# A change to a kernel

A Trainium2 kernel in raw Bass for eight cores. Each change is traced through the code before it is run; then its result is given, and at the end why.

## The inputs

From the reference program:

~~~python
kernel_name = 'mk_audio_tower_d1_tok_audfeat1024_r4_edd173'
~~~

The reference program's inputs, by name, type and shape, before any split over the cores:

~~~text
x: float32 [128, 250, 256]
L0_tok_w: float32 [256, 256]
L0_attn_time_maa_x: float32 [256]
L0_attn_time_maa_wkvrg: float32 [5, 256]
L0_attn_tm_w1: float32 [256, 160]
L0_attn_tm_w2: float32 [5, 32, 256]
L0_attn_time_decay: float32 [256]
L0_attn_td_w1: float32 [256, 64]
L0_attn_td_w2: float32 [64, 256]
L0_attn_time_faaaa: float32 [16, 16]
L0_attn_Wr: float32 [256, 256]
L0_attn_Wk: float32 [256, 256]
L0_attn_Wv: float32 [256, 256]
L0_attn_Wg: float32 [256, 256]
L0_attn_Wo: float32 [256, 256]
L0_attn_ln_w: float32 [256]
L0_attn_ln_b: float32 [256]
L0_ffn_combine_weights: float32 [2048, 8]
L0_ffn_top_idx: int32 [512, 8]
L0_ffn_W1: float32 [8, 256, 1024]
L0_ffn_b1: float32 [8, 1024]
L0_ffn_W2: float32 [8, 1024, 256]
L0_ffn_b2: float32 [8, 256]
~~~

## The kernel

This version passes the check below. Parts that the changes do not touch are left out, as marked.

~~~python
from contextlib import ExitStack
import concourse.bass as bass
from concourse import mybir
F32 = mybir.dt.float32
I32 = mybir.dt.int32
BF16 = mybir.dt.bfloat16
ALU = mybir.AluOpType
ACT = mybir.ActivationFunctionType
AX_X = mybir.AxisListType.X
P = 128
C = 256
NC = C // P
T = 125
B = 128
NCORES = 8
BL = B // NCORES
EPS = 1e-5
SIZES = (4, 4, 4, 4)
NG = len(SIZES)
assert sum(SIZES) == BL
STARTS = tuple(sum(SIZES[:g]) * T for g in range(NG))
GB = max(SIZES)
GT = GB * T
K = 16
HEADS = P // K
LORA = 32
NMIX = 5
DW = 64
UNITS = NC * K
BATCH = 4
BATCHES = UNITS // BATCH
QUAD = 32
VREP_RING, RING, RS_RING = 6, 4, 10
PADS, MADE = 3, 6
E, CAP, FF, NTOK = 8, 512, 1024, 2048
NF = FF // P
TPE = CAP // P
HALVES = 2
NH = NF // HALVES
W_RING = 2 * HALVES
EARLY = 5
MOE = "moe"
MSEQ = -(-NTOK // T)
MFULL = MSEQ // NCORES
MT = MFULL * T + NTOK - (MSEQ - 1) * T
MTILES = -(-MT // P)
PLACES = 104
PASSES = -(-MT // PLACES)
assert PLACES <= P
assert MSEQ == NCORES * MFULL + 1 and MT <= STARTS[NG - 2]
COL = {"maa_x": 0, "maa": NC, "decay": NC * 6, "u": NC * 7, "ln_w": NC * 8, "ln_b": NC * 9}
NPAR = NC * 10
AHEAD_SLOT = {"tok0": 0, "tok1": 1, "mean": 4, "var": 7}
AHEAD_STEP = {"gate": 3, "cent": 5, "xn": 9, "sx": 10, "xxx": 11}
DIFF_STEP = 26
FRONT_SLOT = {"m": 12, "m4": 13, "td": 20, "ww0": 23, "ww1": 23, "v0": 18, "v1": 19, "k0": 21, "k1": 22, "r0": 24, "r1": 25,
              **{f"delta{f}{c}": (17, 16, 15, 20, 23)[f] for f in range(NMIX) for c in range(NC)}}
ADD_TURN = {2: 1, 1: 2, 3: 3, 4: 4}
MIX_PART = {2: 0, 1: 1, 0: 2, 3: 0, 4: 1}
MIX_AFTER = {3: "v1", 4: "k1"}
LOAD_STEP = 10
GATE_SLOT = {"g0": 1, "g1": 2}
RUK_SLOT = {"ruk0": 3, "ruk1": 8}
TABLE_SLOTS = {**{(n, u): name for n in range(NG) for u, name in ((7, "exp"), (12, "tanh"), (22, "exp"), (31, "tanh"))},
               (NG - 1, 4): "gelu", (NG - 1, 8): "exp", (NG - 1, 12): "gelu", (NG - 1, 28): "gelu",
               (NG, 4): "gelu", (NG, 9): "exp", (NG, 11): "gelu", (NG, 27): "exp", (NG, 29): "gelu", (NG + 1, 8): "exp"}
SCAN_SLOT = {"var0": 27}
TAIL_SLOT = {"var1": 9, "out0": 18, "out1": 20}
TAKE_0, TAKE_1 = 23, 7
YLAG = 5
FRONT_BANKS, TAIL_BANKS = 4, 1
NORM_WALK = 2
NORM_SLOT = {"mean": 22, "var": 25, "turn0": 28, "turn1": 29, "turn2": 30}
EXPERT_AT = [(n * UNITS + u) for n, u in ((NG - 1, 4), (NG - 1, 13), (NG - 1, 19), (NG, 4), (NG, 11), (NG, 16), (NG, 21), (NG, 26))]
PICK_LAG, GATHER_LAG, HALF_LAG, OUT_LAG = -4, -2, 2, 4
LISTS_SLOT, SPREAD_SLOT = 4, 0
SCATTER_SLOT = {6: (0, 1), 10: (2, 3, 4), 14: (5, 6, 7)}
LAST_WALK = NG + 1
def walks():
    def at(g):
        return g if 0 <= g < NG else None
    return [(at(s + 1), at(s + 1), at(s), at(s - 1)) for s in range(-1, NG + 1)]
def due(n, u, lag):
    return [e for e in range(E) if EXPERT_AT[e] + lag == n * UNITS + u]
def pe_uses(kind):
    uses = []
    for n, (ahead, front, scan, tail) in enumerate(walks()):
        stages = {"front": [(front, FRONT_SLOT), (ahead, AHEAD_SLOT), (scan, GATE_SLOT)],
                  "tail": [(tail, TAIL_SLOT), (scan, RUK_SLOT), (scan, SCAN_SLOT)]}[kind]
        uses += ((n, slot, order, use, g) for order, (g, slots) in enumerate(stages) if g is not None
                       for use, slot in slots.items())
        if kind == "front" and n == NORM_WALK:
            uses += [(n, slot, 3, use, MOE) for use, slot in NORM_SLOT.items()]
    if kind == "front":
        for e in range(PASSES * E):
            for order, (use, lag) in enumerate((("gather", GATHER_LAG), ("h0_", 0), ("h1_", HALF_LAG), ("o", OUT_LAG))):
                if e < E:
                    uses.append((*divmod(EXPERT_AT[e] + lag, UNITS), 4 + order, f"{use}{e}", MOE))
                else:
                    uses.append((len(walks()), e, 4 + order, f"{use}{e}", MOE))
    uses.sort()
    return [(n, slot, use, g) for n, slot, _, use, g in uses]
FRONT_TURN = {(use, g): n for n, (_, _, use, g) in enumerate(pe_uses("front"))}
TAIL_TURN = {(use, g): n for n, (_, _, use, g) in enumerate(pe_uses("tail"))}
def value_of(u):
    return u % BATCH * (K // BATCH) + u % K // BATCH
def lora_rows(f):
    first = f * LORA if f < NMIX - 1 else (f - 1) * LORA
    return slice(first, first + LORA)
def wait(eng, sem, value):
    if value > 0:
        eng.wait_ge(sem, value)
def tower(nc, d):
    with ExitStack() as ctx:
        def sb(name, shape, dt=F32):
            return ctx.enter_context(nc.sbuf_tensor(name, shape, dt))
        def ps(name):
            return ctx.enter_context(nc.psum_tensor(name, [P, 512], F32))
        def sem(name):
            return ctx.enter_context(nc.semaphore(name))
        w_tok, w_r, w_k, w_v, w_g, w_o = (sb(n, [P, NC, C]) for n in ("w_tok", "w_r", "w_k", "w_v", "w_g", "w_o"))
        tm_w1 = sb("tm_w1", [P, NC, NMIX * LORA])
        tm_w2 = sb("tm_w2", [P, NMIX, C])
        td_w1 = sb("td_w1", [P, NC, P])
        td_w2 = sb("td_w2", [P, C])
        head_u = sb("head_u", [P, NC, P])
        head_mean = sb("head_mean", [P, P])
        head_to_value = sb("head_to_value", [P, P])
        value_sum = sb("value_sum", [P, K // BATCH, QUAD])
        w_v_sum = sb("w_v_sum", [P, NC * NC, HEADS])
        mean_w = sb("mean_w", [P, P])
        eps4 = sb("eps4", [P, 1])
        eps1 = sb("eps1", [P, 1])
        ahead_buf = sb("ahead_buf", [P, 4 * NC * GT])
        def ahead_part(first, chunks):
            return ahead_buf[:, first * GT:(first + chunks) * GT].rearrange("p (c n) -> p c n", n=GT)
        x_in = ahead_part(0, 2 * NC)
        diff, h2 = x_in[:, 0:NC], x_in[:, NC:2 * NC]
        th = cent = ahead_part(2 * NC, NC)
        sq_xxx = ahead_part(3 * NC, NC)
        h_res = sb("h_res", [P, 3, NC, GT])
        rstd = sb("rstd", [P, GT])
        xn = sb("xn", [P, NC, GB, T + 1])
        sx = sb("sx", [P, NC, GT])
        m_buf = sb("m_buf", [P, 3 * GT])
        m_a, m_b, td_h = (m_buf[:, n * GT:(n + 1) * GT] for n in range(3))
        mixed = sb("mixed", [P, 3, NC, GT])
        rk = m_buf[:, 0:NC * GT].rearrange("p (c n) -> p c n", n=GT)
        w_s = sb("w_s", [P, NC, GB, T])
        k_s = sb("k_s", [P, NC, GT])
        r_s = sb("r_s", [P, 2, NC, GB, T])
        v_f = sb("v_f", [P, NC, GT])
        gate = sb("gate", [P, 2, NC, GT])
        y_now = sb("y_now", [P, NC, GT])
        vrep = sb("vrep", [P, VREP_RING, GT])
        kv = sb("kv", [P, GT])
        state = sb("state", [P, RING, GT + 1])
        rs = sb("rs", [P, RS_RING, GT])
        y = sb("y", [P, NC, GT])
        y_sq = sb("y_sq", [P, NC, GT])
        params = sb("params", [P, NPAR])
        ident = sb("ident", [P, P])
        slots = sb("slots", [P, P])
        slot_col = sb("slot_col", [P, 1])
        b1 = sb("b1", [P, E, NF])
        b2 = sb("b2", [E, C])
        h_moe = sb("h_moe", [P, NC, MT])
        idx = sb("idx", [P, E * TPE], I32)
        idx_f = sb("idx_f", [P, E * TPE])
        row_of = sb("row_of", [P, E, E], BF16)
        pos8 = sb("pos8", [E, MT])
        scale8 = sb("scale8", [E, MT])
        pos_t = sb("pos_t", [P, MTILES, E])
        most8 = sb("most8", [E, 1])
        most = sb("most", [1, 1])
        overflow = sb("overflow", [1, 1], I32)
        x_rows = sb("x_rows", [P, MTILES, C])
        weights = sb("weights", [P, W_RING, 2 * NC * FF // HALVES])
        hid = sb("hid", [P, NF, PLACES])
        x_got = sb("x_got", [P, 2, NC * PLACES])
        pick = sb("pick", [P, 2, MTILES, PLACES])
        o_rows = sb("o_rows", [P, E, C])
        flat_weights = weights[:].rearrange("p s n -> p (s n)")
        same = flat_weights[:, 0:E * TPE * MT // 2].bitcast(BF16).rearrange("p (t n) -> p t n", n=MT)
        flat_gate = gate[:].rearrange("p a c n -> p (a c n)")
        ids = flat_gate[:, 0:MT]
        own_w, present, places, ones8 = (flat_gate[0:E, (n + 1) * MT:(n + 2) * MT] for n in range(4))
        moe_cent, moe_sq, moe_xn = (weights[:, W_RING - 1, n * NC * MT:(n + 1) * NC * MT]
                                    .rearrange("p (c n) -> p c n", n=MT) for n in range(3))
        W_PART = NC * FF // HALVES
        w1 = weights[:, :, 0:W_PART].rearrange("p s (c f) -> p s c f", c=NC)
        w2 = weights[:, :, W_PART:2 * W_PART].rearrange("p s (n c) -> p s n c", c=C)
        flat_xn, flat_sx = xn[:].rearrange("p c b t -> p (c b t)"), sx[:].rearrange("p c n -> p (c n)")
        wide = [(ahead_buf, n * 2 * MT) for n in range(E - 2)] + [(flat_xn, 0), (flat_sx, 0)]
        scale_wide = [part[:, at:at + MT] for part, at in wide]
        pos_wide = [part[:, at + MT:at + 2 * MT] for part, at in wide]
        spread = mixed[:].rearrange("p f c n -> p (f c n)")[:, 0:E * MT].rearrange("p (e n) -> p e n", n=MT)
        front_bank = [ps(f"front{n}") for n in range(FRONT_BANKS)]
        tail_bank = [ps(f"tail{n}") for n in range(TAIL_BANKS)]
        y_ps = ps("y_ps")
        w_ps = ps("w_ps")
        k_ps = ps("k_ps")
        sum_banks = (w_ps, k_ps)
        params_ready = sem("params_ready")
        lists_ready = sem("lists_ready")
        biases_ready = sem("biases_ready")
        picks_made = sem("picks_made")
        same_ready = sem("same_ready")
        counted = sem("counted")
        count_step = sem("count_step")
        pos_ready = sem("pos_ready")
        turned = sem("turned")
        turned_read = sem("turned_read")
        flag_ready = sem("flag_ready")
        moe_squared = sem("moe_squared")
        moe_rstd_ready = sem("moe_rstd_ready")
        moe_xn_ready = sem("moe_xn_ready")
        w_loaded = [sem(f"w_loaded{n}") for n in range(W_RING)]
        pick_ready = sem("pick_ready")
        rows_zeroed = sem("rows_zeroed")
        lists_wide = [sem(f"lists_wide{n}") for n in range(E)]
        spread_made = sem("spread_made")
        outputs_padded = sem("outputs_padded")
        scattered = sem("scattered")
        places_moved = sem("places_moved")
        moe_summed = sem("moe_summed")
        moe_stored = sem("moe_stored")
        tok_ready = sem("tok_ready")
        small_ready = sem("small_ready")
        big_ready = sem("big_ready")
        zeroed = sem("zeroed")
        made = sem("made")
        w_v_summed = sem("w_v_summed")
        w_v_ready = sem("w_v_ready")
        front_filled = [sem(f"front_filled{n}") for n in range(FRONT_BANKS)]
        front_read = [sem(f"front_read{n}") for n in range(FRONT_BANKS)]
        tail_filled = [sem(f"tail_filled{n}") for n in range(TAIL_BANKS)]
        tail_read = [sem(f"tail_read{n}") for n in range(TAIL_BANKS)]
        x_loaded = sem("x_loaded")
        diff_ready = sem("diff_ready")
        gated = sem("gated")
        h_ready = sem("h_ready")
        res_ready = sem("res_ready")
        squared = sem("squared")
        rstd_ready = sem("rstd_ready")
        xn_ready = sem("xn_ready")
        sx_ready = sem("sx_ready")
# ... lines 248 to 269 left out
        def place(use, g):
            if (use, g) in FRONT_TURN:
                turn, n = divmod(FRONT_TURN[use, g], FRONT_BANKS)
                return front_bank[n], turn, front_filled[n], front_read[n]
            turn, n = divmod(TAIL_TURN[use, g], TAIL_BANKS)
            return tail_bank[n], turn, tail_filled[n], tail_read[n]
        def bank_of(use, g):
            return place(use, g)[0]
        def read_sem(use, g):
            return place(use, g)[3]
        def free(eng, use, g):
            _, turn, _, read = place(use, g)
            wait(eng, read, turn)
        def filled(eng, use, g):
            _, turn, fill, _ = place(use, g)
            wait(eng, fill, turn + 1)
        def was_read(eng, use, g):
            _, turn, _, read = place(use, g)
            wait(eng, read, turn + 1)
        def cols(g):
            return MT if g == MOE else SIZES[g] * T
        def by_seq(ap):
            return ap.rearrange("p (b t) -> p b t", t=T)
        def moe_cols(g):
            return min(max(MT - STARTS[g], 0), cols(g))
        def stores(count):
            return sum(moe_cols(g) < cols(g) for g in range(max(count, 0)))
        def rows_of(j):
            return min(P, MT - j * P)
        def load_unit(eng, unit):
            e, half = divmod(unit, HALVES)
            for part in range(2):
                eng.dma_start(weights[:, unit % W_RING, part * W_PART:(part + 1) * W_PART],
                              d["W"][e % E, half, :, part * W_PART:(part + 1) * W_PART]) \
                    .then_inc(w_loaded[unit % W_RING], 16)
        def load_lists(eng, e):
            for to, source in ((scale_wide, scale8), (pos_wide, pos8)):
                eng.dma_start(to[e % E], source[e % E:e % E + 1, :].unsqueeze(1).to_broadcast([1, P, MT])) \
                    .then_inc(lists_wide[e % E], 16)
        def if_overflow(engine):
            engine.wait_ge(flag_ready, 1)
            return engine.If(engine.value_load(overflow[0:1, 0:1], min_val=0, max_val=1) > 0)
        block = ctx.enter_context(nc.Block())
        def each_slot(eng_slot):
            for n, stages in enumerate(walks()):
                for u in range(UNITS):
                    eng_slot(n, u, *stages)
        def load_x(eng, g):
            eng.dma_start(x_in[:, :, 0:cols(g)], x_dram[:, :, STARTS[g]:STARTS[g] + cols(g)]).then_inc(x_loaded, 16)
        def load_square(eng, tile, name, done):
            eng.dma_start(tile[:], d[name].rearrange("(c p) n -> p c n", p=P)).then_inc(done, 16)
        SMALL = 1 + NMIX + 2 + 4
        def x_f(f):
            return mixed[:, MIX_PART[f]]
        def make_diff(engine, g):
            engine.tensor_tensor(diff[:, :, 0:cols(g)], x_in[:, 0:NC, 0:cols(g)], x_in[:, NC:2 * NC, 0:cols(g)],
                                 ALU.subtract).then_inc(diff_ready, 1)
        def make_sx(engine, g):
            for c in range(NC):
                last = engine.tensor_tensor(by_seq(sx[:, c, 0:cols(g)]), xn[:, c, 0:SIZES[g], 0:T],
                                            xn[:, c, 0:SIZES[g], 1:T + 1], ALU.subtract)
            last.then_inc(sx_ready, 1)
# ... lines 332 to 350 left out
            def spread_values(u, g):
                c, v = u // K, value_of(u)
                if u % K == 0:
                    sp.wait_ge(v_stored[g % 2][c], 16 * (g // 2 + 1))
                wait(sp, kv_ready, g * UNITS + u - VREP_RING + 1)
                rows = d["v_rows"][g % 2, c, v * HEADS:(v + 1) * HEADS, 0:cols(g)]
                at = (g * UNITS + u) % VREP_RING
                sp.dma_start(vrep[:, at, 0:cols(g)], rows.unsqueeze(0).to_broadcast([K, HEADS, cols(g)])) \
                    .then_inc(vrep_loaded[at], 16)
# ... lines 360 to 381 left out
        def _(pe):
            pe.wait_ge(made, MADE)
            pe.wait_ge(tok_ready, 16)
            def dense(use, g, weights, moving):
                bank, _, fill, _ = place(use, g)
                free(pe, use, g)
                for i in range(NC):
                    last = nc.tensor.matmul(bank[:, 0:cols(g)], weights(i), moving(i)[:, 0:cols(g)],
                                            start=(i == 0), stop=(i == NC - 1))
                last.then_inc(fill, 1)
            def single(use, g, weights, moving):
                bank, _, fill, _ = place(use, g)
                free(pe, use, g)
                nc.tensor.matmul(bank[:, 0:cols(g)], weights, moving[:, 0:cols(g)], start=True, stop=True) \
                    .then_inc(fill, 1)
            def choose_rows():
                pe.wait_ge(picks_made, E + 1)
                for t in range(E * TPE):
                    if t % TPE == 0:
                        pe.wait_ge(same_ready, t // TPE + 1)
                    last = nc.tensor.matmul(y_ps[0:E, 0:MT], row_of[:, t // TPE, :], same[:, t, :],
                                            start=(t == 0), stop=(t == E * TPE - 1))
                last.then_inc(counted, 1)
            def turn_places():
                pe.wait_ge(pos_ready, 1)
                for j in range(MTILES):
                    rows = slice(j * P, j * P + rows_of(j))
                    nc.tensor.transpose(y_ps[0:rows_of(j), j * E:(j + 1) * E], pos8[:, rows], ident[0:E, 0:E])
                at = MTILES * E
                nc.tensor.transpose(y_ps[0:1, at:at + E], most8[:], ident[0:E, 0:E]).then_inc(turned, 1)
# ... lines 412 to 414 left out
                    for group in range(NG):
                        if moe_cols(group):
                            was_read(pe, "out0", group)
                            was_read(pe, "out1", group)
                    dense(use, g, lambda i: mean_w[:], lambda i: h_moe[:, i, :])
                elif use == "var":
                    pe.wait_ge(moe_squared, 1)
                    dense(use, g, lambda i: mean_w[:], lambda i: moe_sq[:, i, :])
                else:
                    j = int(use[-1])
                    pe.wait_ge(moe_xn_ready, 1)
                    free(pe, use, g)
                    for i in range(NC):
                        last = nc.tensor.transpose(bank[0:rows_of(j), i * P:(i + 1) * P],
                                                   moe_xn[:, i, j * P:j * P + rows_of(j)], ident[:])
                    last.then_inc(fill, 1)
            def gather(e):
                pe.wait_ge(pick_ready, e + 1)
                if e == 0:
                    for j in range(MTILES):
                        was_read(pe, f"turn{j}", MOE)
                bank, _, fill, _ = place(f"gather{e}", MOE)
                free(pe, f"gather{e}", MOE)
                for i in range(NC):
                    for j in range(MTILES):
                        last = nc.tensor.matmul(bank[:, i * PLACES:(i + 1) * PLACES], x_rows[:, j, i * P:(i + 1) * P],
                                                pick[:, e % 2, j, :], start=(j == 0), stop=(j == MTILES - 1))
                last.then_inc(fill, 1)
            def first_layer(e, half):
                unit, use = e * HALVES + half, f"h{half}_{e}"
                pe.wait_ge(w_loaded[unit % W_RING], 32 * (unit // W_RING + 1))
                was_read(pe, f"gather{e}", MOE)
                bank, _, fill, _ = place(use, MOE)
                free(pe, use, MOE)
                for n in range(NH):
                    for i in range(NC):
                        last = nc.tensor.matmul(bank[:, n * PLACES:(n + 1) * PLACES],
                                                w1[:, unit % W_RING, i, n * P:(n + 1) * P],
                                                x_got[:, e % 2, i * PLACES:(i + 1) * PLACES],
                                                start=(i == 0), stop=(i == NC - 1))
                last.then_inc(fill, 1)
            def second_layer(e):
                bank, _, fill, _ = place(f"o{e}", MOE)
                free(pe, f"o{e}", MOE)
                for n in range(NF):
                    if n % NH == 0:
                        was_read(pe, f"h{n // NH}_{e}", MOE)
                    unit = e * HALVES + n // NH
                    last = nc.tensor.matmul(bank[0:PLACES, 0:C], hid[:, n, :], w2[:, unit % W_RING, n % NH, :],
                                            start=(n == 0), stop=(n == NF - 1))
                last.then_inc(fill, 1)
            def scatter(e):
                if e == 0:
                    pe.wait_ge(biases_ready, 16 * 4)
                    pe.wait_ge(scanned, NG * UNITS)
                    for c in range(NC):
                        nc.tensor.matmul(sum_banks[c][:, 0:MT], b2[:, c * P:(c + 1) * P], scale8[:], start=True,
                                         stop=False, skip_group_check=True)
                was_read(pe, f"o{e}", MOE)
                pe.wait_ge(spread_made, e + 1)
                for c in range(NC):
                    last = nc.tensor.matmul(sum_banks[c][:, 0:MT], o_rows[:, e % E, c * P:(c + 1) * P],
                                            spread[:, e % E], start=False, stop=True, skip_group_check=True)
                last.then_inc(scattered, 1)
            def moe_use(use):
                if use in NORM_SLOT:
                    norm_use(use, MOE)
                elif use.startswith("gather"):
                    gather(int(use[6:]))
                elif use.startswith("h"):
                    first_layer(int(use[3:]), int(use[1]))
                else:
                    second_layer(int(use[1:]))
            def front_use(use, g):
                chunk = int(use[-1]) if use[-1].isdigit() else 0
                out = slice(chunk * P, (chunk + 1) * P)
                if use in ("tok0", "tok1"):
                    wait(pe, diff_ready, g + 1)
                    dense(use, g, lambda i: w_tok[:, i, out], lambda i: diff[:, i, :])
                elif use == "mean":
                    wait(pe, h_ready, g + 1)
                    dense(use, g, lambda i: mean_w[:], lambda i: h2[:, i, :])
                elif use == "var":
                    wait(pe, squared, g + 1)
                    dense(use, g, lambda i: mean_w[:], lambda i: sq_xxx[:, i, :])
                elif use in ("m", "m4"):
                    if g == 0 and use == "m":
                        pe.wait_ge(small_ready, 16 * SMALL)
                    wait(pe, xxx_ready, (g + 1) * NC)
                    first = 0 if use == "m" else LORA
                    dense(use, g, lambda i: tm_w1[:, i, first:first + P], lambda i: sq_xxx[:, i, :])
                elif use.startswith("delta"):
                    f = int(use[-2])
                    was_read(pe, "m" if f < NMIX - 1 else "m4", g)
                    single(use, g, tm_w2[:, f, out], m_a if f < NMIX - 1 else m_b)
                elif use == "td":
                    wait(pe, xw_ready, g + 1)
                    dense(use, g, lambda i: td_w1[:, i, :], lambda i: x_f(0)[:, i, :])
                elif use in ("ww0", "ww1"):
                    was_read(pe, "td", g)
                    single(use, g, td_w2[:, out], td_h)
                else:
                    f, weight = {"k": (1, w_k), "v": (2, w_v), "r": (3, w_r), "g": (4, w_g)}[use[0]]
                    wait(pe, xf_ready, g * (NMIX - 1) + ADD_TURN[f])
                    if g == 0:
                        pe.wait_ge(big_ready, 16 * 4)
                        if use[0] == "v":
                            pe.wait_ge(w_v_ready, 1)
                    dense(use, g, lambda i: weight[:, i, out], lambda i: x_f(f)[:, i, :])
            def tail_use(use, g):
                c = int(use[-1])
                if use in ("ruk0", "ruk1"):
                    was_read(pe, f"r{c}", g)
                    single(use, g, head_u[:, c, :], rk[:, c, :])
                elif use in ("var0", "var1"):
                    wait(pe, y_squared, g * NC + c + 1)
                    single(use, g, head_mean[:], y_sq[:, c, :])
                else:
                    wait(pe, z_ready, g * NC + NC)
                    dense(use, g, lambda i: w_o[:, i, c * P:(c + 1) * P], lambda i: y[:, i, :])
            def sum_keys(b, g):
                c, j = divmod(b, K // BATCH)
                wait(pe, rs_ready, g * UNITS + (b + 1) * BATCH)
                if j == 0:
                    wait(pe, y_read, g * NC + c)
                for q in range(BATCH):
                    u = b * BATCH + q
                    last = nc.tensor.matmul(y_ps[q * QUAD:(q + 1) * QUAD, 0:cols(g)], value_sum[:, j, :],
                                            rs[:, (g * UNITS + u) % RS_RING, 0:cols(g)], start=(j == 0),
                                            stop=(j == K // BATCH - 1))
                last.then_inc(y_part, 1)
            uses = [(n, slot, use, g, kind, f) for kind, f in (("front", front_use), ("tail", tail_use))
                    for n, slot, use, g in pe_uses(kind)]
            def slot(n, u, ahead, front, scan, tail):
                if n == 0 and u == AHEAD_SLOT["var"] + 1:
                    choose_rows()
                if n == 0 and u == FRONT_SLOT["m4"] + 1:
                    turn_places()
                b, off = divmod(u - YLAG, BATCH)
                if off == BATCH - 1:
                    if b >= 0 and scan is not None:
                        sum_keys(b, scan)
                    if b < 0 and tail is not None:
                        sum_keys(BATCHES + b, tail)
                for walk, at, use, g, kind, emit in uses:
                    if (walk, at) == (n, u):
                        if g == MOE:
                            moe_use(use)
                        else:
                            emit(use, g)
                if n == LAST_WALK:
                    for e in SCATTER_SLOT.get(u, ()):
                        scatter(e)
            each_slot(slot)
            with if_overflow(nc.tensor):
                for e in range(E, PASSES * E):
                    gather(e)
                    for half in range(HALVES):
                        first_layer(e, half)
                    second_layer(e)
                    scatter(e)
        @block.vector
        def _(dve):
            nc.vector.memset(tm_w2[:], 0.0).then_inc(zeroed, 1)
            nc.vector.memset(td_w1[:], 0.0).then_inc(zeroed, 1)
            nc.vector.memset(td_w2[:], 0.0).then_inc(zeroed, 1)
            nc.vector.memset(mean_w[:], 1.0 / C).then_inc(made, 1)
            nc.vector.memset(eps4[:], 4 * EPS).then_inc(made, 1)
            nc.vector.memset(eps1[:], EPS).then_inc(made, 1)
            nc.vector.memset(w_s[:, :, :, 0:1], 0.0)
            nc.vector.memset(r_s[:, :, :, :, 0:1], 0.0).then_inc(made, 1)
            nc.vector.memset(state[:, :, 0:1], 0.0).then_inc(made, 1)
            nc.vector.memset(xn[:, :, :, 0:1], 0.0).then_inc(made, 1)
            def set_up():
                dve.wait_ge(small_ready, 16 * SMALL)
                dve.wait_ge(params_ready, 16)
                for c in range(NC):
                    u_col = params[:, COL["u"] + c:COL["u"] + c + 1]
                    nc.vector.tensor_scalar(head_u[:, c, :], head_to_value[:], u_col, None, ALU.mult)
                nc.vector.tensor_scalar(head_mean[:], head_mean[:], 1.0 / K, None, ALU.mult)
                by_head = w_v[:].rearrange("p i (o v h) -> p (i o) h v", o=NC, h=HEADS)
                nc.vector.tensor_reduce(w_v_sum[:], by_head, AX_X, ALU.add).then_inc(w_v_summed, 1)
                dve.wait_ge(w_v_summed, 1)
                for n in range(NC * NC):
                    total = w_v_sum[:, n].unsqueeze(2).to_broadcast([P, HEADS, K])
                    last = nc.vector.scalar_tensor_tensor(by_head[:, n], total, -1.0 / K, by_head[:, n], ALU.mult,
                                                          ALU.add)
                last.then_inc(w_v_ready, 1)
            def compare_lists(first, last_expert):
                if first == 0:
                    dve.wait_ge(lists_ready, 16 * 4)
                    nc.vector.tensor_copy(idx_f[:], idx[:]).then_inc(count_step, 1)
                    dve.wait_ge(count_step, 1)
                for t in range(first * TPE, last_expert * TPE):
                    last = nc.vector.tensor_scalar(same[:, t, :], ids, idx_f[:, t:t + 1], None, ALU.is_equal)
                    if t % TPE == TPE - 1:
                        last.then_inc(same_ready, 1)
            def place_rows():
                dve.wait_ge(counted, 1)
                count = y_ps[0:E, 0:MT]
                nc.vector.memset(o_rows[P - QUAD:, :, :], 0.0).then_inc(outputs_padded, 1)
                nc.vector.memset(ones8, 1.0).then_inc(count_step, 1)
                nc.vector.tensor_tensor(scale8[:], count, own_w, ALU.mult).then_inc(count_step, 1)
                nc.vector.tensor_scalar(present, count, 1.0, None, ALU.min).then_inc(count_step, 1)
                dve.wait_ge(count_step, 4)
                nc.vector.tensor_tensor_scan(places, ones8, present, 0.0, ALU.mult, ALU.add).then_inc(count_step, 1)
                dve.wait_ge(count_step, 5)
                nc.vector.tensor_tensor(places, places, present, ALU.mult).then_inc(count_step, 1)
                dve.wait_ge(count_step, 6)
                nc.vector.tensor_reduce(most8[:], places, AX_X, ALU.max)
                nc.vector.tensor_scalar(pos8[:], places, -1.0, None, ALU.add).then_inc(pos_ready, 1)
            def take_places():
                nc.vector.memset(pos_t[:], -1.0).then_inc(turned_read, 1)
                dve.wait_ge(turned, 1)
                dve.wait_ge(turned_read, 1)
                for j in range(MTILES):
                    rows = rows_of(j)
                    nc.vector.tensor_copy(pos_t[0:rows, j, :], y_ps[0:rows, j * E:(j + 1) * E])
                at = MTILES * E
                nc.vector.tensor_reduce(most[:], y_ps[0:1, at:at + E], AX_X, ALU.max).then_inc(turned_read, 1)
                dve.wait_ge(turned_read, 2)
                nc.vector.tensor_scalar(overflow[:], most[:], float(PLACES), None, ALU.is_gt).then_inc(flag_ready, 1)
            def make_pick(e):
                if e >= 2:
                    filled(dve, f"gather{e - 2}", MOE)
                nc.vector.tensor_tensor(pick[:, e % 2], slots[:, 0:PLACES].unsqueeze(1).to_broadcast([P, MTILES, PLACES]),
                                        pos_t[:, :, e % E:e % E + 1].to_broadcast([P, MTILES, PLACES]),
                                        ALU.is_equal).then_inc(pick_ready, 1)
            def make_spread(e):
                dve.wait_ge(lists_wide[e % E], 32 * (e // E + 1))
                wait(dve, scattered, e - E + 1)
                nc.vector.scalar_tensor_tensor(spread[:, e % E], pos_wide[e % E], slot_col[:],
                                               scale_wide[e % E], ALU.is_equal, ALU.mult) \
                    .then_inc(spread_made, 1)
            def multiply(u, g):
                c = u // K
                if u == 0:
                    was_read(dve, "k0", g)
                    was_read(dve, "k1", g)
                count = g * UNITS + u
                wait(dve, vrep_loaded[count % VREP_RING], 16 * (count // VREP_RING + 1))
                wait(dve, scanned, count)
                if u % K == 0:
                    keys = k_s[:, c, 0:cols(g)]
                else:
                    wait(dve, k_placed, g * NC + c + 1)
                    keys = k_ps[:, 0:cols(g)]
                nc.vector.tensor_tensor(kv[:, 0:cols(g)], vrep[:, count % VREP_RING, 0:cols(g)], keys, ALU.mult) \
                    .then_inc(kv_ready, 1)
            def scan_unit(u, g):
                if u == 0:
                    wait(dve, decay_ready, g * NC + NC)
                wait(dve, kv_ready, g * UNITS + u + 1)
                wait(dve, rs_ready, g * UNITS + u + 1 - RING)
                if u % K == 0:
                    w = w_s[:, u // K, 0:SIZES[g]].rearrange("p b t -> p (b t)")
                else:
                    wait(dve, w_placed, g * NC + u // K + 1)
                    w = w_ps[:, 0:cols(g)]
                nc.vector.tensor_tensor_scan(state[:, u % RING, 1:cols(g) + 1], w,
                                             kv[:, 0:cols(g)],
                                             0.0, ALU.mult, ALU.add).then_inc(scanned, 1)
            def take_y(c, g):
                wait(dve, y_part, g * BATCHES + (c + 1) * (K // BATCH))
                if g > 0:
                    filled(dve, "out1", g - 1)
                nc.vector.tensor_tensor(y[:, c, 0:cols(g)], y_ps[:, 0:cols(g)], y_now[:, c, 0:cols(g)],
                                        ALU.add).then_inc(y_read, 1)
            def slot(n, u, ahead, front, scan, tail):
                if n == 0 and u == 0:
                    dve.wait_ge(x_loaded, 16)
                    make_diff(nc.vector, 0)
                    compare_lists(0, EARLY)
                if n == 0 and u == AHEAD_STEP["cent"] + 1:
                    compare_lists(EARLY, E)
                if n == 0 and u == FRONT_SLOT["m"]:
                    set_up()
                    place_rows()
                if n == 0 and u == FRONT_SLOT["m4"] + 1:
                    take_places()
                if n == NORM_WALK and u == NORM_SLOT["mean"] + 1:
                    filled(dve, "mean", MOE)
                    dve.wait_ge(counted, 1)
                    mean = bank_of("mean", MOE)[:, 0:MT].unsqueeze(1).to_broadcast([P, NC, MT])
                    nc.vector.tensor_tensor(moe_cent, h_moe[:], mean, ALU.subtract).then_inc(read_sem("mean", MOE), 1)
                if n == NORM_WALK and u == NORM_SLOT["var"] + 2:
                    dve.wait_ge(moe_rstd_ready, 1)
                    for i in range(NC):
                        last = nc.vector.tensor_tensor(moe_xn[:, i, :], moe_cent[:, i, :], rstd[:, 0:MT], ALU.mult)
                    last.then_inc(moe_xn_ready, 1)
                if n == 1 and u == 2:
                    dve.wait_ge(biases_ready, 16 * 4)
                for e in due(n, u, PICK_LAG):
                    make_pick(e)
                if n == LAST_WALK and u == SPREAD_SLOT:
                    for e in range(E):
                        make_spread(e)
                if scan is not None:
                    multiply(u, scan)
                    scan_unit(u, scan)
                if scan is not None:
                    for c in range(NC):
                        if u == RUK_SLOT[f"ruk{c}"] + 1:
                            use = f"ruk{c}"
                            filled(dve, use, scan)
                            was_read(dve, f"v{c}", scan)
                            wait(dve, y_read, (scan - 1) * NC + c + 1)
                            nc.vector.tensor_tensor(y_now[:, c, 0:cols(scan)], bank_of(use, scan)[:, 0:cols(scan)],
                                                    v_f[:, c, 0:cols(scan)], ALU.mult) \
                                .then_inc(read_sem(use, scan), 1)
                    if u == TAKE_0:
                        take_y(0, scan)
                if tail is not None:
                    g = tail
                    if u == TAKE_1:
                        take_y(1, g)
                    for c in range(NC):
                        use = f"out{c}"
                        if u == TAIL_SLOT[use] + 1:
                            filled(dve, use, g)
                            wait(dve, res_ready, g + 1)
                            first = moe_cols(g)
                            if first:
                                last = nc.vector.tensor_tensor(
                                    h_moe[:, c, STARTS[g]:STARTS[g] + first], bank_of(use, g)[:, 0:first],
                                    h_res[:, g % 3, c, 0:first], ALU.add)
                            if first < cols(g):
                                last = nc.vector.tensor_tensor(
                                    h_res[:, g % 3, c, first:cols(g)], bank_of(use, g)[:, first:cols(g)],
                                    h_res[:, g % 3, c, first:cols(g)], ALU.add)
                            last.then_inc(read_sem(use, g), 1)
                if front is not None:
                    g = front
                    for f in range(NMIX):
                        if u == FRONT_SLOT[f"delta{f}0"] + 1:
                            for c in range(NC):
                                use = f"delta{f}{c}"
                                maa = params[:, COL["maa"] + f * NC + c:COL["maa"] + f * NC + c + 1]
                                filled(dve, use, g)
                                if f in MIX_AFTER:
                                    filled(dve, MIX_AFTER[f], g)
                                nc.vector.scalar_tensor_tensor(x_f(f)[:, c, 0:cols(g)], bank_of(use, g)[:, 0:cols(g)],
                                                               maa, sx[:, c, 0:cols(g)], ALU.add, ALU.mult) \
                                    .then_inc(read_sem(use, g), 1)
                    for c in range(NC):
                        if u == FRONT_SLOT[f"r{c}"] + 1:
                            use = f"r{c}"
                            wait(dve, r_copied, g * NC + c + 1)
                            was_read(dve, "k1", g)
                            nc.vector.tensor_tensor(rk[:, c, 0:cols(g)], bank_of(use, g)[:, 0:cols(g)],
                                                    k_s[:, c, 0:cols(g)], ALU.mult) \
                                .then_inc(read_sem(use, g), 1)
                if ahead is not None:
                    g = ahead
                    if u == AHEAD_STEP["gate"]:
                        was_read(dve, "tok0", g)
                        was_read(dve, "tok1", g)
                        nc.vector.scalar_tensor_tensor(th[:, :, 0:cols(g)], th[:, :, 0:cols(g)], 1.0,
                                                       diff[:, :, 0:cols(g)], ALU.add, ALU.mult).then_inc(gated, 1)
                        wait(dve, gated, g + 1)
                        nc.vector.scalar_tensor_tensor(h2[:, :, 0:cols(g)], x_in[:, NC:2 * NC, 0:cols(g)], 2.0,
                                                       th[:, :, 0:cols(g)], ALU.mult, ALU.add).then_inc(h_ready, 1)
                    if u == AHEAD_STEP["cent"]:
                        filled(dve, "mean", g)
                        mean = bank_of("mean", g)[:, 0:cols(g)].unsqueeze(1).to_broadcast([P, NC, cols(g)])
                        nc.vector.tensor_tensor(cent[:, :, 0:cols(g)], h2[:, :, 0:cols(g)], mean, ALU.subtract) \
                            .then_inc(read_sem("mean", g), 1)
                    if u == AHEAD_STEP["xn"]:
                        wait(dve, rstd_ready, g + 1)
                        wait(dve, xf_ready, g * (NMIX - 1))
                        for c in range(NC):
                            last = nc.vector.tensor_tensor(xn[:, c, 0:SIZES[g], 1:T + 1], by_seq(cent[:, c, 0:cols(g)]),
                                                           by_seq(rstd[:, 0:cols(g)]), ALU.mult)
                        last.then_inc(xn_ready, 1)
                    if u == AHEAD_STEP["sx"] and g == 0:
                        dve.wait_ge(xn_ready, 1)
                        make_sx(nc.vector, g)
                    if u == AHEAD_STEP["xxx"]:
                        if g == 0:
                            dve.wait_ge(params_ready, 16)
                        wait(dve, sx_ready, g + 1)
                        for c in range(NC):
                            maa_x = params[:, COL["maa_x"] + c:COL["maa_x"] + c + 1]
                            nc.vector.scalar_tensor_tensor(by_seq(sq_xxx[:, c, 0:cols(g)]), by_seq(sx[:, c, 0:cols(g)]),
                                                           maa_x, xn[:, c, 0:SIZES[g], 1:T + 1], ALU.mult, ALU.add) \
                                .then_inc(xxx_ready, 1)
            each_slot(slot)
            with if_overflow(nc.vector):
                for e in range(E, PASSES * E):
                    if e % E == 0:
                        filled(dve, f"gather{e - 1}", MOE)
                        nc.vector.tensor_scalar(pos_t[:], pos_t[:], float(PLACES), None, ALU.subtract) \
                            .then_inc(places_moved, 1)
                        nc.vector.tensor_scalar(slot_col[:], slot_col[:], float(PLACES), None, ALU.add) \
                            .then_inc(places_moved, 1)
                        dve.wait_ge(places_moved, 2 * (e // E))
                    make_pick(e)
                    make_spread(e)
                dve.wait_ge(scattered, PASSES * E)
            dve.wait_ge(scattered, E)
            for c in range(NC):
# ... lines 816 to 825 left out
            def read_state(u, g):
                wait(pool, scanned, g * UNITS + u + 1)
                if u == 0:
                    wait(pool, r_copied, g * NC + NC)
                wait(pool, y_part, (g * UNITS + u - RS_RING) // BATCH + 1)
                r = r_s[:, g % 2, u // K, 0:SIZES[g]].rearrange("p b t -> p (b t)")
                nc.gpsimd.tensor_tensor(rs[:, (g * UNITS + u) % RS_RING, 0:cols(g)], r,
                                        state[:, u % RING, 0:cols(g)], ALU.mult) \
                    .then_inc(rs_ready, 1)
            def normalise(c, g):
                wait(pool, yrstd_ready, g * NC + c + 1)
                nc.gpsimd.tensor_tensor(y[:, c, 0:cols(g)], y[:, c, 0:cols(g)], y_sq[:, c, 0:cols(g)],
                                        ALU.mult).then_inc(yn_ready, 1)
            def apply_gate(c, g):
                wait(pool, affine_ready, g * NC + c + 1)
                was_read(pool, f"g{c}", g)
                nc.gpsimd.tensor_tensor(y[:, c, 0:cols(g)], y[:, c, 0:cols(g)],
                                        gate[:, g % 2, c, 0:cols(g)], ALU.mult).then_inc(z_ready, 1)
# ... lines 844 to 877 left out
        def _(act):
            def tanh_tables():
                nc.scalar.preload_act_table_set("silu_and_others")
# ... lines 881 to 885 left out
            act.dma_start(head_to_value[:], d["head_to_value"]).then_inc(small_ready, 16)
            act.dma_start(value_sum[:], d["value_sum"].rearrange("p (j m) -> p j m", m=QUAD)).then_inc(small_ready, 16)
            load_square(act, w_g, "Wg", big_ready)
            load_square(act, w_o, "Wo", big_ready)
            TABLES = {"tanh": "silu_and_others", "exp": "natural_log_exp_and_others", "gelu": "gelu_apprx_tanh_and_others"}
            act.wait_ge(made, MADE)
            def column(name, c):
                return params[:, COL[name] + c:COL[name] + c + 1]
            def inverse_root(out, use, g, eps, done):
                filled(act, use, g)
                nc.scalar.activation(out, bank_of(use, g)[:, 0:cols(g)], ACT.Ln, bias=eps[:]).then_inc(read_sem(use, g), 1)
                was_read(act, use, g)
                nc.scalar.activation(out, out, ACT.Exp, scale=-0.5).then_inc(done, 1)
            def place_keys(c, g):
                was_read(act, f"k{c}", g)
                wait(act, kv_ready, g * UNITS + c * K)
                nc.scalar.copy(k_ps[:, 0:cols(g)], k_s[:, c, 0:cols(g)]).then_inc(k_placed, 1)
            def place_decays(c, g):
                wait(act, decay_ready, g * NC + c + 1)
                wait(act, scanned, g * UNITS + c * K)
                nc.scalar.copy(w_ps[:, 0:cols(g)], w_s[:, c, 0:SIZES[g]].rearrange("p b t -> p (b t)")) \
                    .then_inc(w_placed, 1)
            def square(c, g):
                wait(act, y_read, g * NC + c + 1)
                wait(act, yn_ready, (g - 1) * NC + c + 1)
                nc.scalar.activation(y_sq[:, c, 0:cols(g)], y[:, c, 0:cols(g)], ACT.Square).then_inc(y_squared, 1)
            def take_rows(e):
                use = f"gather{e}"
                filled(act, use, MOE)
                if e >= 2:
                    filled(act, f"h{HALVES - 1}_{e - 2}", MOE)
                nc.scalar.copy(x_got[:, e % 2, :], bank_of(use, MOE)[:, 0:NC * PLACES]).then_inc(read_sem(use, MOE), 1)
            def gelu(e, half):
                use = f"h{half}_{e}"
                filled(act, use, MOE)
                if e > 0:
                    filled(act, f"o{e - 1}", MOE)
                for n in range(half * NH, (half + 1) * NH):
                    at = n % NH * PLACES
                    last = nc.scalar.activation(hid[:, n, :], bank_of(use, MOE)[:, at:at + PLACES], ACT.Gelu_apprx_tanh,
                                                bias=b1[:, e % E, n:n + 1])
                last.then_inc(read_sem(use, MOE), 1)
            def take_outputs(e):
                filled(act, f"o{e}", MOE)
                act.wait_ge(outputs_padded, 1)
                wait(act, scattered, e - E + 1)
                nc.scalar.copy(o_rows[0:PLACES, e % E, :], bank_of(f"o{e}", MOE)[0:PLACES, 0:C]) \
                    .then_inc(read_sem(f"o{e}", MOE), 1)
            def slot(n, u, ahead, front, scan, tail):
# ... lines 935 to 1080 left out
def core_sequences():
    rest = list(range(MSEQ, B))
    cores = []
    for j in range(NCORES):
        own = list(range(j * MFULL, (j + 1) * MFULL)) + ([MSEQ - 1] if j == 0 else [])
        cores.append(own + [rest.pop(0) for _ in range(BL - len(own))])
    return cores
def kernel(**inputs):
# ... lines 1089 to 1091 left out
    def get(name):
        return np.asarray(inputs[name])
    def columns(a):
        return a.reshape(-1, P).T
# ... lines 1096 to 1101 left out
    shared = {
# ... lines 1103 to 1111 left out
        "head_to_value": (own[:, None] % HEADS == own % HEADS).astype(np.float32),
        "value_sum": (np.arange(QUAD) == np.arange(K // BATCH)[:, None] * HEADS + (own % HEADS)[:, None, None])
        .astype(np.float32).reshape(P, -1),
        "idx": idx.reshape(TPE, P, E).transpose(1, 2, 0).reshape(P, E * TPE),
# ... lines 1116 to 1140 left out
    d = {name[3:]: nc.dram_tensor(name, a.shape, mybir.dt.from_np(a.dtype), kind="ExternalInput").ap()
         for name, a in in_maps[0].items()}
    d["v_rows"] = nc.dram_tensor("v_rows", (2, NC, P, GT), F32, kind="Internal").ap()
    d["out"] = nc.dram_tensor("out", (C, BL * T), F32, kind="ExternalOutput").ap()
# ... lines 1145 to 1151 left out
~~~

## The check

Each version is built for the chip and then run in the instruction-level simulator with its race detector on. The run must end, and the outputs must be finite and agree with the reference within bounds. A version can fail by a data race, a semaphore race, a deadlock, NaN or inf, wrong values, a read of memory that it has not written, or a refusal by the build. The simulator fills memory that was never written with NaN and refuses most reads of bytes that still belong to an earlier tile.

## Change 1, to the kernel above

~~~diff
--- before.py
+++ after.py
@@ -44,7 +44,7 @@
 MFULL = MSEQ // NCORES
 MT = MFULL * T + NTOK - (MSEQ - 1) * T
 MTILES = -(-MT // P)
-PLACES = 104
+PLACES = 48
 PASSES = -(-MT // PLACES)
 assert PLACES <= P
 assert MSEQ == NCORES * MFULL + 1 and MT <= STARTS[NG - 2]
~~~

### Trace

1. The diff has one hunk: `PLACES` goes from 104 to 48. It touches `PASSES`; the shapes of `hid`, `x_got` and `pick`; the PSUM ranges of `gather`, `first_layer` and `second_layer`; the row range written in `o_rows`; the overflow threshold; and the places shift in the overflow loops.

2. Constants. MSEQ = ceil(2048/125) = 17 and MFULL = 2. MT = 250 + 2048 - 2000 = 298 and MTILES = 3. `PASSES` = ceil(298/104) = 3 before and ceil(298/48) = 7 now, so `PASSES * E` is 56. The asserts hold: 48 <= 128, 17 = 8*2+1, and 298 <= `STARTS[2]` = 1000. All buffers shrink, so no space sum is needed.

3. PSUM ranges. `gather` writes 2*48 = 96 columns, `first_layer` writes NH*48 = 192 columns, and `second_layer` writes `bank[0:48, 0:256]`. Each stays within one 512-column bank. The stationary operand `hid[:, n, :]` is 128 x 48, which is legal. The consumers `take_rows` (96 columns), `gelu` (48 at `n % NH * 48`) and `take_outputs` (`[0:PLACES, 0:C]`) follow the same constant. This closes.

4. Turn tables. `pe_uses("front")` appends e = 8..55 after the walks, so the bank assignment of the first eight experts is unchanged. Pass 0 keeps its turns and `free`/`filled` thresholds.

5. Does `pick` still cover the right places? `slots[:, 0:48]` is compared with `pos_t`, so pass 0 picks places 0..47. The flag is `most > 48`. An expert has 512 list entries over 2048 tokens; core 0 holds 298 of those tokens, about 74 entries when spread evenly, so places above 47 are likely and the overflow branch would be taken. There the tensor `pos_t` drops by 48 and `slot_col` rises by 48 per pass. The printed Vector wait is `2 * (e // E)`, which matches two increments per pass. The other engines' overflow code is partly left out, so no verdict is rested on it.

6. Who writes all 128 rows of `o_rows`? Two printed writers exist. `place_rows` does `nc.vector.memset(o_rows[P - QUAD:, :, :], 0.0)`, rows 96..127. `take_outputs` does `nc.scalar.copy(o_rows[0:PLACES, e % E, :], ...)`. Before, rows 0..103 joined with 96..127 covered everything. Now the copy covers 0..47, so rows 48..95 have no writer in either. `o_rows` is its own `sb("o_rows", [P, E, C])`, with no printed alias that might fill them.

7. Does anything read rows 48..95? `scatter(e)` runs `matmul(sum_banks[c][:, 0:MT], o_rows[:, e % E, c * P:(c + 1) * P], spread[:, e % E], start=False, ...)`. The stationary operand takes all 128 partitions, so contraction rows 48..95 are included. For e = 0, c = 0 that is 48 rows x 128 columns never written. The waits there, `was_read(pe, "o0", MOE)` and `spread_made >= 1`, order the copy and the spread but fill no extra row.

8. Could `spread` mask them? `make_spread` computes (`pos_wide` == `slot_col`) * `scale_wide` over all 128 partitions. Where the comparison fails the moving value is 0, but a NaN weight times 0 is still NaN. The Trainium skill's "TensorE: Matmul & The Clock Gate" page gives the operation as `lhsT.T @ rhs`: every contraction row enters each sum. So every one of the 298 columns on all 128 output partitions of `w_ps` and `k_ps` becomes NaN. The setup of `slot_col` is not printed, but no finite value there would help.

9. Does the NaN survive? The bias matmul opens the sum with `start=True`, and later scatters use `start=False`, so they add onto NaN. The Trainium skill's "PSUM — Partial Sum Buffer" page states that a matmul without `first_mm` accumulates where the bit is set. The final Vector code after `dve.wait_ge(scattered, E)` starts a `for c in range(NC)` loop whose body is left out; the summed banks carry the MoE result, so NaN is expected in the output.

10. Is anything met earlier? The first scatter is at `SCATTER_SLOT[6]` in the last walk, before the overflow branch. The walk's waits depend on counts of experts and units, which did not change for e < 8. No new deadlock or race appears in pass 0 from printed lines. The memset and the copy formerly overlapped on rows 96..103, ordered by `outputs_padded`; now they are disjoint.

11. Weighing: the gap in rows 48..95 of `o_rows` is certain on every schedule and independent of routing, and comes before any overflow pass. Its root is unwritten SBUF, which the simulator holds as NaN. In a plain allocation with no earlier tile, the symptom forecast is NaN in the scatter sums, rather than a refused read. Overflow-pass hazards rank behind it.

Verdict before the run: it produces NaN or inf (chance of passing: 3 in 100).

### Result

The version read memory that it had not written, or went out of bounds.

~~~text
RuntimeError: Attempt to read data for sbuf tensor o_rows (id: 64) accessed memory that's partially uninitialized
~~~

## Trying a fix

Steps 6 and 7 found this: the partially uninitialized `o_rows` holds the unwritten rows 48..95 that `scatter` reads. If the full contraction is kept, the repair must supply zeros, since `spread` can match places there. Widening the memset in `place_rows` does so for any `PLACES` and keeps the full contraction.

~~~diff
--- before.py
+++ after.py
@@ -613,5 +613,5 @@
                 dve.wait_ge(counted, 1)
                 count = y_ps[0:E, 0:MT]
-                nc.vector.memset(o_rows[P - QUAD:, :, :], 0.0).then_inc(outputs_padded, 1)
+                nc.vector.memset(o_rows[:], 0.0).then_inc(outputs_padded, 1)
                 nc.vector.memset(ones8, 1.0).then_inc(count_step, 1)
                 nc.vector.tensor_tensor(scale8[:], count, own_w, ALU.mult).then_inc(count_step, 1)
~~~

All 128 rows now have a writer. The larger overlap with the copy into rows 0..47 is ordered by `act.wait_ge(outputs_padded, 1)`, and rows 48..127 stay zero in every pass. No count or space total moves. The remaining risk is the overflow branch, which the lower threshold likely takes for the first time and whose loads and Activation code are partly left out. The printed Tensor and Vector waits there fit seven passes. Chance of passing: 77 in 100.

The patched version passed the check.

The run confirms that the widened memset cures the fault, though the patched version was not run on a chip. The change keeps `PLACES` at 48. Rows 0..47 are zeroed and then overwritten, under a wait that was already there, so no order is added. The run does not show whether the overflow branch was taken. That `spread` can match places past 47 rests on the left-out setup of `slot_col`.

## Why change 1 failed

The rule is that every row a matmul contracts must have been written. It comes from the message and from the product `lhsT.T @ rhs` in the Trainium skill's page on TensorE. Before the change, the copy of 104 rows met the padding that starts at row 96.

A chip could be harmed. A NaN left in those rows survives a zero in `spread`, and a finite leftover counts wherever `spread` is nonzero. The effect on a chip is not run.

The trace in hindsight. Steps 6 and 7 decided it, and they hold. The predicted symptom was wrong: the verdict "it produces NaN or inf" and three of the steps behind it do not fit the run. Step 8 says that every column of `w_ps` and `k_ps` "becomes NaN", but the read was refused, so no such sum was formed. Step 9 says that "NaN is expected in the output", but the run stopped before any output was compared. Step 11 forecasts NaN "rather than a refused read", and the simulator refused the read. The result settles step 6's doubt about a hidden writer of `o_rows`. It settles nothing about the overflow passes: the patched version passed, but whether its inputs take that branch is not printed. Steps 5, 8 and 9 touched left-out lines.

To carry over. When a size constant shrinks, recount for every buffer that a matmul reads in full whether the rows written by the copy and by the fixed-size padding still meet, and expect an unwritten SBUF row to be refused at the read.
